# First full version: layer norm, block-sparse attention and top-2 expert FFN for 16 batches, hand-synchronised across five engines

A Trainium2 kernel in raw Bass, reviewed for correctness before it was run.

## The reference

~~~python
import numpy as np
import jax
import jax.numpy as jnp
def _softmax(x, axis=-1):
    return jax.nn.softmax(x, axis=axis)
def _gelu(x):
    return jax.nn.gelu(x, approximate=True)
def _silu(x):
    return jax.nn.silu(x)
def _sigmoid(x):
    return jax.nn.sigmoid(x)
def _layernorm(x, axis=-1, eps=1e-05):
    m = jnp.mean(x, axis=axis, keepdims=True)
    v = jnp.var(x, axis=axis, keepdims=True)
    return (x - m) / jnp.sqrt(v + eps)
def _scatter_add(tgt, idx, src, axis=0):
    return tgt.at[idx].add(src)
def _segment_sum(src, seg, n):
    return jax.ops.segment_sum(src, seg, n)
kernel_name = 'mk_prb_d1_jaxref_r8_406f87'
def setup_inputs(seed: int=0):
    np.random.seed(seed)
    _w = jnp.asarray
    def _L0_attn_setup():
        import jax, jax.numpy as jnp
        import numpy as np
        D_MODEL = 128
        H = 16
        BZ = 64
        key = jax.random.key(seed)
        ks = jax.random.split(key, 9)
        B, N = (4, 512)
        s = 1.0 / np.sqrt(D_MODEL)
        x = jax.random.normal(ks[0], (B, N, D_MODEL), jnp.float32)
        Wq = jax.random.normal(ks[1], (D_MODEL, D_MODEL), jnp.float32) * s
        Wk = jax.random.normal(ks[2], (D_MODEL, D_MODEL), jnp.float32) * s
        Wv = jax.random.normal(ks[3], (D_MODEL, D_MODEL), jnp.float32) * s
        Wo = jax.random.normal(ks[4], (D_MODEL, D_MODEL), jnp.float32) * s
        bq = jax.random.normal(ks[5], (D_MODEL,), jnp.float32) * 0.01
        bk = jax.random.normal(ks[6], (D_MODEL,), jnp.float32) * 0.01
        bv = jax.random.normal(ks[7], (D_MODEL,), jnp.float32) * 0.01
        bo = jax.random.normal(ks[8], (D_MODEL,), jnp.float32) * 0.01
        return {'x': x, 'Wq': Wq, 'bq': bq, 'Wk': Wk, 'bk': bk, 'Wv': Wv, 'bv': bv, 'Wo': Wo, 'bo': bo}
    _L0_attn_in = _L0_attn_setup()
    def _L0_ffn_setup():
        import jax, jax.numpy as jnp
        import numpy as np
        BS, L, D = (4, 256, 128)
        H, E, K = (8, 16, 2)
        HD = D // H
        I = 512 // H
        key = jax.random.key(seed)
        ks = jax.random.split(key, 10)
        s = lambda k, shp, fan: jax.random.normal(k, shp, jnp.float32) / np.sqrt(fan)
        return {'x': jax.random.normal(ks[0], (BS, L, D), jnp.float32), 'Wm': s(ks[1], (D, D), D), 'bm': jnp.zeros((D,), jnp.float32), 'expert_emb': jax.random.normal(ks[2], (HD, E), jnp.float32), 'W1': s(ks[3], (E, HD, I), HD), 'b1': jnp.zeros((E, I), jnp.float32), 'W2': s(ks[4], (E, I, HD), I), 'b2': jnp.zeros((E, HD), jnp.float32), 'Wo': s(ks[5], (D, D), D), 'bo': jnp.zeros((D,), jnp.float32)}
    _L0_ffn_in = _L0_ffn_setup()
    _d = {'L0_attn_x': _L0_attn_in['x'], 'L0_attn_Wq': _L0_attn_in['Wq'], 'L0_attn_bq': _L0_attn_in['bq'], 'L0_attn_Wk': _L0_attn_in['Wk'], 'L0_attn_bk': _L0_attn_in['bk'], 'L0_attn_Wv': _L0_attn_in['Wv'], 'L0_attn_bv': _L0_attn_in['bv'], 'L0_attn_Wo': _L0_attn_in['Wo'], 'L0_attn_bo': _L0_attn_in['bo'], 'L0_ffn_Wm': _L0_ffn_in['Wm'], 'L0_ffn_bm': _L0_ffn_in['bm'], 'L0_ffn_expert_emb': _L0_ffn_in['expert_emb'], 'L0_ffn_W1': _L0_ffn_in['W1'], 'L0_ffn_b1': _L0_ffn_in['b1'], 'L0_ffn_W2': _L0_ffn_in['W2'], 'L0_ffn_b2': _L0_ffn_in['b2'], 'L0_ffn_Wo': _L0_ffn_in['Wo'], 'L0_ffn_bo': _L0_ffn_in['bo']}
    _x0 = _d['L0_attn_x']
    _d['L0_attn_x'] = jax.random.normal(jax.random.fold_in(jax.random.key(seed), 1), (16, 512, 128), dtype=_x0.dtype)
    del _x0
    return _d
def reference(L0_attn_x, L0_attn_Wq, L0_attn_bq, L0_attn_Wk, L0_attn_bk, L0_attn_Wv, L0_attn_bv, L0_attn_Wo, L0_attn_bo, L0_ffn_Wm, L0_ffn_bm, L0_ffn_expert_emb, L0_ffn_W1, L0_ffn_b1, L0_ffn_W2, L0_ffn_b2, L0_ffn_Wo, L0_ffn_bo):
    def _L0_attn_ref(x, Wq, bq, Wk, bk, Wv, bv, Wo, bo):
        import jax, jax.numpy as jnp
        import numpy as np
        D_MODEL = 128
        H = 16
        BZ = 64
        B, N, _ = x.shape
        Dh = D_MODEL // H
        nb = N // BZ
        scale = 1.0 / jnp.sqrt(jnp.asarray(Dh, x.dtype))
        q = (x @ Wq + bq).reshape(B, N, H, Dh).transpose(0, 2, 1, 3)
        k = (x @ Wk + bk).reshape(B, N, H, Dh).transpose(0, 2, 1, 3)
        v = (x @ Wv + bv).reshape(B, N, H, Dh).transpose(0, 2, 1, 3)
        qb = q.reshape(B, H, nb, BZ, Dh)
        kb = k.reshape(B, H, nb, BZ, Dh)
        vb = v.reshape(B, H, nb, BZ, Dh)
        att0 = jnp.einsum('bhqd,bhkd->bhqk', qb[:, :, 0], k) * scale
        out0 = jnp.einsum('bhqk,bhkd->bhqd', jax.nn.softmax(att0, axis=-1), v)
        bi = jnp.arange(1, nb)
        widx = jnp.stack([bi, bi - 1, jnp.minimum(bi + 1, nb - 1)], axis=1)
        kw = kb[:, :, widx]
        vw = vb[:, :, widx]
        ones = jnp.ones_like(bi, dtype=bool)
        valid = jnp.stack([ones, ones, bi + 1 <= nb - 1], axis=1)
        att = jnp.einsum('bhnqd,bhnwkd->bhnqwk', qb[:, :, 1:], kw) * scale
        att = jnp.where(valid[None, None, :, None, :, None], att, -jnp.inf)
        p = jax.nn.softmax(att.reshape(B, H, nb - 1, BZ, 3 * BZ), axis=-1)
        p = p.reshape(B, H, nb - 1, BZ, 3, BZ)
        outw = jnp.einsum('bhnqwk,bhnwkd->bhnqd', p, vw)
        out = jnp.concatenate([out0[:, :, None], outw], axis=2)
        out = out.reshape(B, H, N, Dh).transpose(0, 2, 1, 3).reshape(B, N, D_MODEL)
        return out @ Wo + bo
    def _L0_ffn_ref(x, Wm, bm, expert_emb, W1, b1, W2, b2, Wo, bo):
        import jax, jax.numpy as jnp
        import numpy as np
        BS, L, D = (4, 256, 128)
        H, E, K = (8, 16, 2)
        HD = D // H
        I = 512 // H
        bs, L_, d = x.shape
        h = x @ Wm + bm
        t = h.reshape(bs * L_ * H, HD)
        logits = t @ expert_emb
        w = jax.nn.softmax(logits, axis=-1)
        topw, topi = jax.lax.top_k(w, K)
        hmid = jax.nn.gelu(jnp.einsum('td,edi->tei', t, W1) + b1, approximate=False)
        eo = jnp.einsum('tei,eio->teo', hmid, W2) + b2
        sel = jnp.take_along_axis(eo, topi[:, :, None], axis=1)
        comb = (sel * topw[:, :, None]).sum(axis=1)
        out = comb.reshape(bs, L_, d)
        return out @ Wo + bo
    x = L0_attn_x
    xn = _layernorm(x, axis=-1)
    x = x + _L0_attn_ref(xn, L0_attn_Wq, L0_attn_bq, L0_attn_Wk, L0_attn_bk, L0_attn_Wv, L0_attn_bv, L0_attn_Wo, L0_attn_bo) + _L0_ffn_ref(xn, L0_ffn_Wm, L0_ffn_bm, L0_ffn_expert_emb, L0_ffn_W1, L0_ffn_b1, L0_ffn_W2, L0_ffn_b2, L0_ffn_Wo, L0_ffn_bo)
    return x
_drawn_inputs = setup_inputs
def setup_inputs(seed=0):
    import zlib
    import numpy as np
    out = dict(_drawn_inputs(seed))
    spreads = {'L0_ffn_bm': (0.0, 0.1),
     'L0_ffn_b1': (0.0, 0.1),
     'L0_ffn_b2': (0.0, 0.1),
     'L0_ffn_bo': (0.0, 0.1)}
    factors = {'L0_attn_bq': 38.231, 'L0_attn_bk': 64.0, 'L0_attn_bv': 5.843, 'L0_attn_bo': 6.164}
    for name, (base, spread) in spreads.items():
        noise = np.random.default_rng([zlib.crc32(name.encode()), seed]).standard_normal(out[name].shape)
        drawn = base * np.exp(spread * noise) if base else spread * noise
        out[name] = jnp.asarray(drawn.astype(out[name].dtype))
    for name, factor in factors.items():
        out[name] = (out[name] * factor).astype(out[name].dtype)
    return out
~~~

## The kernel

A first version; none has passed the check yet.

The kernel computes x + attention(LN(x)) + FFN(LN(x)), one batch at a time, with each engine running its own program under counting semaphores. While one batch is in its attention phase, the next batch's normalisation, routing and projections are prepared. Precision-critical products (q·k, t·W1, gates) are split into three bf16 parts and stacked along the contraction axis. Softmax maxima are found in a first scoring pass and subtracted in a second pass through three extra contraction rows holding −1. FFN hidden activations, gated results and attention probabilities share one SBUF arena, and the batch loop peels its first and last trips.

~~~python
from contextlib import ExitStack
import concourse.bass as bass
from concourse import mybir
F32 = mybir.dt.float32
BF16 = mybir.dt.bfloat16
U32 = mybir.dt.uint32
ALU = mybir.AluOpType
ACT = mybir.ActivationFunctionType
AX = mybir.AxisListType
B, N, D = 16, 512, 128
P = 128
NT = N // P
AH, AD = 16, 8
NG = AH // 2
BZ = 64
NBK = N // BZ
FH, FD = 8, 16
NE, HID = 16, 64
NTILE = NE * HID // P
EPS = 1e-5
SCALE = float(AD) ** -0.5
TERMS = [(0, 0), (0, 1), (0, 2), (1, 0), (1, 1), (2, 0)]
QK_ROWS = len(TERMS) * AD
HALF = 64
FFN_ROWS = len(TERMS) * FD
GATE_ROWS = 3 * NE
BIG = 3.0e38
HEAD_ORDER = [0, 2, 4, 6, 1, 3, 5, 7]
GROUPS = FH * NTILE // 2
G_RING = 8
UNITS = [[(0, 0), (1, 128), (7, 320), (2, 512), (3, 768)], [(4, 0), (5, 256), (6, 512)]]
UNIT_WIDTH = [1024, 768]
PAIR_WIDTH = sum(UNIT_WIDTH)
def query_runs(m):
    if m < 3:
        return [(0, BZ * (m + 2))]
    last = min(m + 1, NBK - 1)
    return [(0, BZ), (BZ * (m - 1), BZ * (last - m + 2))]
def key_range(i):
    if i == 0:
        return 0, N
    return BZ * (i - 1), BZ * min(i + 2, NBK)
CHUNKS = [[(0, 0)], [(1, 0), (2, 192), (7, 384)], [(3, 0), (4, 192)], [(5, 0), (6, 192)]]
REDUCES = [[(0, 0, 1, 512)], [(1, 0, 2, 192), (7, 384, 1, 128)], [(3, 0, 2, 192)], [(5, 0, 2, 192)]]
FIRST_CHUNK_GROUP = 11
C_PREP = 3
C_USES = 1 + C_PREP + 2
S_PREP = 3
S_USES = 1 + 4 * NG + 1 + S_PREP + 1
class Count:
    def __init__(self):
        self.base, self.n = 0, 0
    def up(self, k=1):
        self.n += k
        return self.base + self.n
    @property
    def now(self):
        return self.base + self.n
def over_batches(eng, counts, prologue, body):
    prologue()
    before = [c.n for c in counts]
    body(0, True)
    per = [c.n - k for c, k in zip(counts, before)]
    with eng.Fori(1, B - 1, 1) as b:
        for c, k, p in zip(counts, before, per):
            c.base, c.n = b * p + k, 0
        body(b, True)
    for c, k, p in zip(counts, before, per):
        c.base, c.n = (B - 1) * p + k, 0
    body(B - 1, False)
def wait(eng, sem, value):
    if not (isinstance(value, int) and value <= 0):
        eng.wait_ge(sem, value)
def program(nc, x, wq, bq, wk, bk, wv, bv, wo_a, wm, bm, emb, w1b1, w2, b2, wo_f, bo_a, bo_f,
            ident_d, gate_spread_d, head_sum_d, den_spread_d, rank_d, minus_d, zero_d, out):
    with ExitStack() as ctx:
        def sb(name, shape, dt=F32):
            return ctx.enter_context(nc.sbuf_tensor(name, shape, dt))
        def ps(name, shape):
            return ctx.enter_context(nc.psum_tensor(name, shape, F32))
        def sem(name):
            return ctx.enter_context(nc.semaphore(name))
        wq_sb, wk_sb, wv_sb, wm_sb, wof_sb = (sb(n, [P, D]) for n in ("wq", "wk", "wv", "wm", "wof"))
        woa_sb = sb("woa", [P, 2, D])
        bias3 = sb("bias3", [P, 3])
        bv_sb = sb("bv", [P, D])
        bo_two = sb("bo_two", [P, 2, D])
        bo_sb = sb("bo", [P, D])
        emb_sb = sb("emb", [P, P])
        arena = sb("arena", [P, 2 * G_RING * 2 * N])
        hid = arena[:, 0:G_RING * 2 * N].rearrange("p (r a n) -> p r a n", a=2, n=N)
        gated = arena[:, G_RING * 2 * N:].rearrange("p (h n) -> p h n", n=N)
        prob = arena[:, 0:NG * PAIR_WIDTH].rearrange("p (g w) -> p g w", g=NG)
        w1raw = arena[0:FD + 1, 0:NE * HID]
        w1tmp = arena[0:FD + 1, NE * HID:2 * NE * HID]
        w1parts = arena[0:FD + 1, 2 * NE * HID:4 * NE * HID].bitcast(BF16)[:, 0:3 * NE * HID].rearrange(
            "p (c n) -> p c n", c=3)
        w1_st = sb("w1_st", [FFN_ROWS + 3, NE * HID], BF16)
        w2_sb = sb("w2", [P, NTILE, 32])
        b2_sb = sb("b2", [P, P])
        ident = sb("ident", [P, P])
        gate_spread = sb("gate_spread", [P, 4, P], BF16)
        head_sum = sb("head_sum", [P, 2, 32])
        den_spread = sb("den_spread", [P, P])
        rank = sb("rank", [P, NT * FH * NE])
        minus_half = sb("minus_half", [P, NT])
        xt = sb("xt", [P, NT, D])
        idle = sb("idle", [P, 1])
        zero_col = sb("zero_col", [P, 1])
        stats = sb("stats", [P, NT, 6])
        mean_var = sb("mean_var", [P, NT, 2])
        var_eps = sb("var_eps", [P, NT])
        rstd = sb("rstd", [P, NT])
        xn = sb("xn", [P, NT, D])
        xnT = sb("xnT", [P, N])
        q32, k32, t32, gT32 = (sb(n, [P, N]) for n in ("q32", "k32", "t32", "gT32"))
        qk_tmp, dve_tmp = sb("qk_tmp", [P, N]), sb("dve_tmp", [P, N])
        q_parts, k_parts, t_parts, g_parts = (sb(n, [P, 3, N], BF16) for n in
                                              ("q_parts", "k_parts", "t_parts", "g_parts"))
        rt = [P, NT * FH * NE]
        z, pz, c1, one1, z2, one2 = (sb(n, rt) for n in ("z", "pz", "c1", "one1", "z2", "one2"))
        top = sb("top", [P, 8, NT * FH])
        t_st = sb("t_st", [FFN_ROWS + 3, FH, N], BF16)
        g_st = sb("g_st", [P, FH // 2, N], BF16)
        q_st = sb("q_st", [P, NG, N], BF16)
        k_dg = sb("k_dg", [P, 2, NG, N], BF16)
        v_dg = sb("v_dg", [P, NBK, NG, 32])
        gates = sb("gates", [P, 2, N])
        mx = sb("mx", [P, P])
        mT32, m_tmp = sb("mT32", [NG * NBK, P]), sb("m_tmp", [NG * NBK, P])
        m_parts = sb("m_parts", [NG * NBK, 3, P], BF16)
        combT = sb("combT", [P, N])
        o_sb = sb("o_sb", [P, 2, N])
        rden = sb("rden", [P, 2, N])
        o_nrm = sb("o_nrm", [P, 2, N])
        xr = sb("xr", [P, NT, D])
        xb = sb("xb", [P, NT, D])
        y = sb("y", [P, NT, D])
        ring = ps("ring", [P, 2, 2, N])
        u_bank, g_bank, s_bank, c_bank = (ps(n, [P, N]) for n in ("u_bank", "g_bank", "s_bank", "c_bank"))
        const_in = sem("const_in")
        made = sem("made")
        w1_split = sem("w1_split")
        w1_in = sem("w1_in")
        x_in, xr_in = sem("x_in"), sem("xr_in")
        var_ready, rstd_ready, xn_ready = sem("var_ready"), sem("rstd_ready"), sem("xn_ready")
        q_split, k_split = sem("q_split"), sem("k_split")
        t_split, g_split, m_split = sem("t_split"), sem("g_split"), sem("m_split")
        t_in, g_in, qk_in, m_in = sem("t_in"), sem("g_in"), sem("qk_in"), sem("m_in")
        pz_ready = sem("pz_ready")
        gate_ready = sem("gate_ready")
        v_ready = sem("v_ready")
        ring_full, ring_free = sem("ring_full"), sem("ring_free")
        u_full, u_free = sem("u_full"), sem("u_free")
        g_full, g_free = sem("g_full"), sem("g_free")
        s_full, s_free = sem("s_full"), sem("s_free")
        c_full, c_free = sem("c_full"), sem("c_free")
        hid_ready, gated_ready, prob_ready = sem("hid_ready"), sem("gated_ready"), sem("prob_ready")
        comb_ready, o_ready, on_ready = sem("comb_ready"), sem("o_ready"), sem("on_ready")
        xb_ready, y_out = sem("xb_ready"), sem("y_out")
        dve_done, act_done, pool_done = sem("dve_done"), sem("act_done"), sem("pool_done")
        x_rows = x.rearrange("(b t p) d -> b p t d", p=P, t=NT)
        out_rows = out.rearrange("(b t p) d -> b p t d", p=P, t=NT)
        loads = [
            (wm_sb[:, :], wm), (ident[:, :], ident_d), (wq_sb[:, :], wq), (wk_sb[:, :], wk),
            (bias3[:, 0:1], bq), (bias3[:, 1:2], bk), (bias3[:, 2:3], bm), (emb_sb[:, :], emb),
            (w1raw[:, :], w1b1), (rank[:, :], rank_d.broadcast_to([P, NT * FH * NE])),
            (wv_sb[:, :], wv), (bv_sb[:, :], bv.broadcast_to([P, D])),
            (w2_sb[:, :, :], w2), (b2_sb[:, :], b2), (gate_spread[:, :, :], gate_spread_d),
            (head_sum[:, :, :], head_sum_d), (den_spread[:, :], den_spread_d),
            (wof_sb[:, :], wo_f), (woa_sb[:, :, :], wo_a),
            (bo_two[:, 0, :], bo_a.broadcast_to([P, D])), (bo_two[:, 1, :], bo_f.broadcast_to([P, D])),
        ]
        N_MADE = 7
        block = ctx.enter_context(nc.Block())
        @block.sync
        def _(sp):
            x_used, xr_used, y_seen = Count(), Count(), Count()
            q_s, k_s, t_s, g_s, m_s = Count(), Count(), Count(), Count(), Count()
            ring_seen = Count()
            counts = [x_used, xr_used, y_seen, q_s, k_s, t_s, g_s, m_s, ring_seen]
            def load_x(b):
                wait(sp, xn_ready, x_used.now)
                x_used.up()
                sp.dma_start(xt[:, :, :], x_rows[b]).then_inc(x_in, 16)
            def restack_ffn():
                sp.wait_ge(t_split, t_s.up())
                for s, (part, _) in enumerate(TERMS):
                    sp.dma_start(t_st[FD * s:FD * (s + 1), :, :], t_parts[:, part, :]).then_inc(t_in, 16)
                sp.wait_ge(g_split, g_s.up())
                for ab in range(2):
                    for part in range(3):
                        r = HALF * ab + NE * part
                        sp.dma_start(g_st[r:r + NE, :, :],
                                     g_parts[HALF * ab:HALF * (ab + 1), part, :]).then_inc(g_in, 16)
            def restack_qk():
                wait(sp, ring_full, ring_seen.now)
                for ab in range(2):
                    r = HALF * ab + QK_ROWS
                    sp.dma_start(q_st[r:r + 3, :, :], zero_d).then_inc(qk_in, 16)
                sp.wait_ge(q_split, q_s.up())
                for ab in range(2):
                    for s, (part, _) in enumerate(TERMS):
                        r = HALF * ab + AD * s
                        sp.dma_start(q_st[r:r + AD, :, :],
                                     q_parts[HALF * ab:HALF * (ab + 1), part, :]).then_inc(qk_in, 16)
                sp.wait_ge(k_split, k_s.up())
                for ab in range(2):
                    for s, (_, part) in enumerate(TERMS):
                        r = HALF * ab + AD * s
                        sp.dma_start(k_dg[r:r + AD, ab, :, :],
                                     k_parts[HALF * ab:HALF * (ab + 1), part, :]).then_inc(qk_in, 16)
            def prologue():
                y_seen.up(S_PREP)
                load_x(0)
                for dst, src in loads:
                    sp.dma_start(dst, src).then_inc(const_in, 16)
                sp.wait_ge(made, N_MADE)
                for ab in range(2):
                    r = HALF * ab + QK_ROWS
                    sp.dma_start(k_dg[r:r + 3, ab, :, :], minus_d).then_inc(w1_in, 16)
                sp.wait_ge(w1_split, 1)
                for s, (_, part) in enumerate(TERMS):
                    sp.dma_start(w1_st[FD * s:FD * (s + 1), :], w1parts[0:FD, part, :]).then_inc(w1_in, 16)
                for part in range(3):
                    r = FFN_ROWS + part
                    sp.dma_start(w1_st[r:r + 1, :], w1parts[FD:FD + 1, part, :]).then_inc(w1_in, 16)
                restack_ffn()
            def body(b, more):
                restack_qk()
                wait(sp, xb_ready, xr_used.now)
                xr_used.up()
                sp.dma_start(xr[:, :, :], x_rows[b]).then_inc(xr_in, 16)
                if more:
                    load_x(b + 1)
                sp.wait_ge(m_split, m_s.up())
                for ab in range(2):
                    for part in range(3):
                        r = HALF * ab + QK_ROWS + part
                        sp.dma_start(q_st[r:r + 1, :, :],
                                     m_parts[:, part, HALF * ab:HALF * (ab + 1)]).then_inc(m_in, 16)
                ring_seen.up(GROUPS + 2 * NG)
                if more:
                    restack_ffn()
                sp.wait_ge(s_free, y_seen.up(S_USES if more else S_USES - S_PREP))
                sp.dma_start(out_rows[b], y[:, :, :]).then_inc(y_out, 16)
            over_batches(sp, counts, prologue, body)
            sp.wait_ge(y_out, 16 * B)
        @block.gpsimd
        def _(pool):
            step = Count()
            var_s, q_s, k_s, xr_s, q_in_s, s_s, c_s = (Count() for _ in range(7))
            counts = [step, var_s, q_s, k_s, xr_s, q_in_s, s_s, c_s]
            def link(ins):
                ins.then_inc(pool_done, 1)
                pool.wait_ge(pool_done, step.up())
            def power():
                pool.wait_ge(var_ready, var_s.up())
                nc.gpsimd.tensor_tensor(rstd[:, :], var_eps[:, :], minus_half[:, :], ALU.pow).then_inc(rstd_ready, 1)
            zeros = zero_col[:, :].broadcast_to([P, N])
            def split(src, parts, done):
                link(nc.gpsimd.tensor_tensor(parts[:, 0, :], src, zeros, ALU.add))
                link(nc.gpsimd.tensor_tensor(qk_tmp[:, :], src, parts[:, 0, :], ALU.subtract))
                link(nc.gpsimd.tensor_tensor(parts[:, 1, :], qk_tmp[:, :], zeros, ALU.add))
                nc.gpsimd.tensor_tensor(parts[:, 2, :], qk_tmp[:, :], parts[:, 1, :], ALU.subtract).then_inc(done, 1)
            def split_qk(q_use, k_use):
                wait(pool, qk_in, q_in_s.now)
                q_in_s.up(26 * 16)
                pool.wait_ge(s_free, s_s.up(q_use))
                split(q32[:, :], q_parts, q_split)
                pool.wait_ge(q_split, q_s.up())
                pool.wait_ge(c_free, c_s.up(k_use))
                split(k32[:, :], k_parts, k_split)
                pool.wait_ge(k_split, k_s.up())
            def prologue():
                nc.gpsimd.memset(zero_col[:, :], 0.0).then_inc(made, 1)
                nc.gpsimd.memset(minus_half[:, :], -0.5).then_inc(made, 1)
                nc.gpsimd.memset(q_st[:, :, :].bitcast(U32), 0).then_inc(made, 1)
                nc.gpsimd.memset(k_dg[:, :, :, :].bitcast(U32), 0).then_inc(made, 1)
                pool.wait_ge(const_in, 16 * len(loads))
                pool.wait_ge(made, N_MADE)
                nc.gpsimd.tensor_tensor(bo_sb[:, :], bo_two[:, 0, :], bo_two[:, 1, :], ALU.add).then_inc(made, 1)
                pool.wait_ge(made, N_MADE + 1)
                power()
                split_qk(S_PREP, C_PREP)
            def body(b, more):
                pool.wait_ge(xr_in, xr_s.up(16))
                wait(pool, s_free, s_s.now)
                for j in range(NT):
                    ins = nc.gpsimd.tensor_tensor(xb[:, j, :], xr[:, j, :], bo_sb[:, :], ALU.add)
                ins.then_inc(xb_ready, 1)
                if more:
                    power()
                    split_qk(S_USES - 1, C_USES - 2)
                    s_s.up()
                    c_s.up(2)
            over_batches(pool, counts, prologue, body)
        @block.scalar
        def _(act):
            ring_s, l2_s, z_s, xnT_s, used = Count(), Count(), Count(), Count(), Count()
            counts = [ring_s, l2_s, z_s, xnT_s, used]
            def gate_exp(use=S_PREP - 1, later=1):
                act.wait_ge(s_free, z_s.up(use))
                z_s.up(later)
                nc.scalar.activation(pz[:, :], z[:, :], ACT.Exp).then_inc(pz_ready, 1)
            def body(b, more):
                for gi in range(GROUPS):
                    act.wait_ge(ring_full, ring_s.up())
                    if gi % 2 == 0:
                        wait(act, u_full, l2_s.now + (gi - G_RING) // 2 + 1 if gi >= G_RING else l2_s.now)
                    nc.scalar.activation(hid[:, gi % G_RING, :, :], ring[:, gi % 2, :, :], ACT.Gelu).then_inc(hid_ready, 1)
                    used.up()
                l2_s.up(2 * FH + 1)
                for g in range(NG):
                    for n in range(2):
                        act.wait_ge(ring_full, ring_s.up())
                        at = n * UNIT_WIDTH[0]
                        src = ring[:, n, :, :].rearrange("p a n -> p (a n)")[:, 0:UNIT_WIDTH[n]]
                        nc.scalar.activation(prob[:, g, at:at + UNIT_WIDTH[n]], src, ACT.Exp).then_inc(prob_ready, 1)
                    if more and g == 3:
                        gate_exp(S_USES - 2, 2)
            over_batches(act, counts, gate_exp, body)
        @block.vector
        def _(dve):
            step = Count()
            x_s, r_s, sf, cf, uf, gf, pz_s = (Count() for _ in range(7))
            m_s, t_s, g_s, t_in_s, g_in_s, m_in_s, xb_s, y_s, comb_s, v_s, o_s = (Count() for _ in range(11))
            counts = [step, x_s, r_s, sf, cf, uf, gf, pz_s, m_s, t_s, g_s, t_in_s, g_in_s, m_in_s, xb_s, y_s,
                      comb_s, v_s, o_s]
            def link(ins):
                ins.then_inc(dve_done, 1)
                dve.wait_ge(dve_done, step.up())
            def split(src, parts, tmp, done):
                link(nc.vector.tensor_copy(parts[:, 0, :], src))
                link(nc.vector.tensor_tensor(tmp, src, parts[:, 0, :], ALU.subtract))
                link(nc.vector.tensor_copy(parts[:, 1, :], tmp))
                nc.vector.tensor_tensor(parts[:, 2, :], tmp, parts[:, 1, :], ALU.subtract).then_inc(done, 1)
            def norm_stats():
                dve.wait_ge(x_in, x_s.up(16))
                for j in range(NT):
                    ins = nc.vector.bn_stats(stats[:, j, :], xt[:, j, :])
                link(ins)
                nc.vector.tensor_copy(idle[:, :], bias3[:, 0:1])
                for j in range(NT):
                    ins = nc.vector.bn_aggr(mean_var[:, j, :], stats[:, j, :])
                link(ins)
                nc.vector.tensor_scalar(var_eps[:, :], mean_var[:, :, 1], EPS, None, ALU.add).then_inc(var_ready, 1)
            def normalise():
                dve.wait_ge(rstd_ready, r_s.up())
                for j in range(NT):
                    ins = nc.vector.tensor_scalar(xn[:, j, :], xt[:, j, :], mean_var[:, j, 0:1], rstd[:, j:j + 1],
                                                  ALU.subtract, ALU.mult)
                ins.then_inc(xn_ready, 1)
            def take_xnT():
                dve.wait_ge(s_full, sf.up())
                nc.vector.tensor_copy(xnT[:, :], s_bank[:, :]).then_inc(s_free, 1)
            def take_t():
                dve.wait_ge(c_full, cf.up())
                nc.vector.tensor_scalar(t32[:, :], c_bank[:, :], bias3[:, 2:3], None, ALU.add).then_inc(c_free, 1)
                dve.wait_ge(c_free, cf.now)
                wait(dve, t_in, t_in_s.now)
                t_in_s.up(16 * len(TERMS))
                split(t32[:, :], t_parts, dve_tmp[:, :], t_split)
                dve.wait_ge(t_split, t_s.up())
            def take_q():
                dve.wait_ge(s_full, sf.up())
                nc.vector.tensor_scalar(q32[:, :], s_bank[:, :], bias3[:, 0:1], SCALE, ALU.add, ALU.mult).then_inc(s_free, 1)
            def take_k():
                dve.wait_ge(c_full, cf.up())
                nc.vector.tensor_scalar(k32[:, :], c_bank[:, :], bias3[:, 1:2], None, ALU.add).then_inc(c_free, 1)
            R = NT * FH // 4
            def by_expert(t):
                return t[:, :].rearrange("p (r e h) -> p r h e", r=R, h=4)
            def per_head(k, spread=True):
                v = top[:, k, :].rearrange("p (r h) -> p r h", h=4)
                return v.unsqueeze(3).broadcast_to([P, R, 4, NE]) if spread else v
            def route():
                dve.wait_ge(s_full, sf.up())
                zp = s_bank[:, :].rearrange("p (r e h) -> p r h e", r=R, h=4)
                link(nc.vector.tensor_reduce(per_head(0, False), zp, AX.X, ALU.max))
                nc.vector.tensor_tensor(by_expert(z), zp, per_head(0), ALU.subtract).then_inc(s_free, 1)
                dve.wait_ge(s_free, sf.now)
                for n, (zz, one) in enumerate([(z, one1), (z2, one2)]):
                    if n == 0:
                        link(nc.vector.scalar_tensor_tensor(c1[:, :], z[:, :], 0.0, rank[:, :], ALU.is_equal, ALU.mult))
                    else:
                        link(nc.vector.scalar_tensor_tensor(z2[:, :], one1[:, :], -BIG, z[:, :], ALU.mult, ALU.add))
                        link(nc.vector.tensor_reduce(per_head(1, False), by_expert(z2), AX.X, ALU.max))
                        link(nc.vector.tensor_tensor(by_expert(one2), by_expert(z2), per_head(1), ALU.is_equal))
                        link(nc.vector.tensor_tensor(c1[:, :], one2[:, :], rank[:, :], ALU.mult))
                    link(nc.vector.tensor_reduce(per_head(2 + n, False), by_expert(c1), AX.X, ALU.max))
                    link(nc.vector.tensor_tensor(by_expert(one), by_expert(c1), per_head(2 + n), ALU.is_equal))
                link(nc.vector.tensor_tensor(c1[:, :], one1[:, :], one2[:, :], ALU.add))
                dve.wait_ge(pz_ready, pz_s.up())
                link(nc.vector.tensor_reduce(per_head(4, False), by_expert(pz), AX.X, ALU.add))
                link(nc.vector.reciprocal(top[:, 5, :], top[:, 4, :]))
                link(nc.vector.tensor_tensor(z2[:, :], pz[:, :], c1[:, :], ALU.mult))
                nc.vector.tensor_tensor(by_expert(c1), by_expert(z2), per_head(5), ALU.mult).then_inc(gate_ready, 1)
            def take_gates():
                dve.wait_ge(c_full, cf.up())
                nc.vector.tensor_copy(gT32[:, :], c_bank[:, :]).then_inc(c_free, 1)
                dve.wait_ge(c_free, cf.now)
                wait(dve, g_in, g_in_s.now)
                g_in_s.up(16 * 6)
                split(gT32[:, :], g_parts, dve_tmp[:, :], g_split)
                dve.wait_ge(g_split, g_s.up())
            def take_v():
                dve.wait_ge(s_full, sf.up())
                for m in range(NBK):
                    for ab in range(2):
                        rows = slice(HALF * ab, HALF * (ab + 1))
                        src = s_bank[rows, m * HALF:(m + 1) * HALF].rearrange("p (g d) -> p g d", d=AD)
                        bias = bv_sb[rows, HALF * ab:HALF * (ab + 1)].rearrange("p (g d) -> p g d", d=AD)
                        ins = nc.vector.tensor_tensor(v_dg[rows, m, :, 16 * ab:16 * ab + AD], src, bias, ALU.add)
                ins.then_inc(s_free, 1)
            def take_max(g, c):
                dve.wait_ge(s_full, sf.up())
                for i, col, n, width in REDUCES[c]:
                    at = g * NBK + i
                    ins = nc.vector.tensor_reduce(mx[:, at:at + n],
                                                  s_bank[:, col:col + n * width].rearrange("p (n w) -> p n w", n=n),
                                                  AX.X, ALU.max)
                ins.then_inc(s_free, 1)
            def take_mT():
                rows = slice(0, NG * NBK)
                dve.wait_ge(s_full, sf.up())
                nc.vector.tensor_copy(mT32[:, :], s_bank[rows, 0:P]).then_inc(s_free, 1)
                dve.wait_ge(s_free, sf.now)
                wait(dve, m_in, m_in_s.now)
                m_in_s.up(16 * 6)
                split(mT32[:, :], m_parts, m_tmp[:, :], m_split)
                dve.wait_ge(m_split, m_s.up())
            def gate_half(n):
                dve.wait_ge(g_full, gf.up())
                nc.vector.tensor_copy(gates[:, n % 2, :], g_bank[:, :]).then_inc(g_free, 1)
                dve.wait_ge(g_free, gf.now)
                dve.wait_ge(u_full, uf.up())
                nc.vector.tensor_tensor(gated[:, n, :], u_bank[:, :], gates[:, n % 2, :], ALU.mult).then_inc(u_free, 1)
            def take_comb():
                dve.wait_ge(c_full, cf.up())
                nc.vector.tensor_copy(combT[:, :], c_bank[:, :]).then_inc(c_free, 1)
            def take_o(grp):
                bank, full, free, cnt = ((u_bank, u_full, u_free, uf), (g_bank, g_full, g_free, gf))[grp]
                dve.wait_ge(full, cnt.up())
                nc.vector.tensor_copy(o_sb[:, grp, :], bank[:, :]).then_inc(free, 1)
            def normalise_o(grp):
                dve.wait_ge(c_full, cf.up())
                nc.vector.reciprocal(rden[:, grp, :], c_bank[:, :]).then_inc(c_free, 1)
                dve.wait_ge(c_free, cf.now)
                nc.vector.tensor_tensor(o_nrm[:, grp, :], o_sb[:, grp, :], rden[:, grp, :], ALU.mult).then_inc(on_ready, 1)
            def finish():
                dve.wait_ge(xb_ready, xb_s.up())
                wait(dve, y_out, y_s.now)
                y_s.up(16)
                dve.wait_ge(s_full, sf.up())
                ins = nc.vector.tensor_tensor(y[:, :, :].rearrange("p t d -> p (t d)"), s_bank[:, :],
                                              xb[:, :, :].rearrange("p t d -> p (t d)"), ALU.add)
                ins.then_inc(s_free, 1)
            def prologue():
                nc.vector.memset(t_st[:, :, :], 1.0).then_inc(made, 1)
                nc.vector.memset(g_st[:, :, :].bitcast(U32), 0).then_inc(made, 1)
                nc.vector.memset(v_dg[:, :, :, :], 0.0).then_inc(made, 1)
                nc.vector.memset(mx[:, :], 0.0)
                dve.wait_ge(made, N_MADE)
                for ab in range(2):
                    rows = slice(HALF * ab, HALF * (ab + 1))
                    ins = nc.vector.memset(v_dg[rows, :, :, 16 * ab + AD:16 * ab + AD + 1], 1.0)
                link(ins)
                dve.wait_ge(const_in, 16 * len(loads))
                norm_stats()
                split(w1raw[:, :], w1parts, w1tmp[:, :], w1_split)
                normalise()
                take_xnT()
                take_t()
                route()
                take_q()
                take_gates()
                take_k()
            def body(b, more):
                half = 0
                chunk = 0
                take_v()
                for gi in range(GROUPS + 3):
                    while chunk < 4 * NG and gi < GROUPS and FIRST_CHUNK_GROUP + chunk // 2 <= gi:
                        take_max(chunk // 4, chunk % 4)
                        chunk += 1
                    if gi >= 3 and gi % 2 == 1 or gi == GROUPS + 2:
                        pass
                    if gi % 2 == 1 and gi >= 3:
                        gate_half(half)
                        half += 1
                    if gi == FIRST_CHUNK_GROUP + 2 * NG:
                        take_mT()
                assert half == 2 * FH
                take_comb()
                if more:
                    norm_stats()
                    normalise()
                    take_xnT()
                    take_t()
                    route()
                    take_q()
                    take_gates()
                    take_k()
                take_o(0)
                normalise_o(0)
                take_o(1)
                normalise_o(1)
                finish()
            over_batches(dve, counts, prologue, body)
        @block.tensor
        def _(pe):
            mm = nc.tensor.matmul
            xn_s, s_uses, c_uses, u_uses, g_uses, ring_uses = (Count() for _ in range(6))
            gate_s, hid_s, prob_s, gated_s, t_in_s, g_in_s, qk_s, m_s, o_s, on_s, y_s = (Count() for _ in range(11))
            counts = [xn_s, s_uses, c_uses, u_uses, g_uses, ring_uses, gate_s, hid_s, prob_s, gated_s, t_in_s, g_in_s,
                      qk_s, m_s, o_s, on_s, y_s]
            def claim(free, uses):
                wait(pe, free, uses.now)
                uses.up()
            def turn_xn():
                pe.wait_ge(xn_ready, xn_s.up())
                claim(s_free, s_uses)
                for j in range(NT):
                    ins = nc.tensor.transpose(s_bank[:, j * P:(j + 1) * P], xn[:, j, :], ident[:, :])
                ins.then_inc(s_full, 1)
            def project(weight, bank, free, uses, full):
                claim(free, uses)
                mm(bank[:, :], weight[:, :], xnT[:, :], start=True, stop=True).then_inc(full, 1)
            def project_t():
                wait(pe, s_free, s_uses.now)
                project(wm_sb, c_bank, c_free, c_uses, c_full)
            def logits():
                wait(pe, c_free, c_uses.now)
                claim(s_free, s_uses)
                for j in range(NT):
                    ins = mm(s_bank[:, j * P:(j + 1) * P], t32[:, j * P:(j + 1) * P], emb_sb[:, :], start=True, stop=True)
                ins.then_inc(s_full, 1)
            def turn_gates():
                pe.wait_ge(gate_ready, gate_s.up())
                claim(c_free, c_uses)
                for j in range(NT):
                    ins = nc.tensor.transpose(c_bank[:, j * P:(j + 1) * P], c1[:, j * P:(j + 1) * P], ident[:, :])
                ins.then_inc(c_full, 1)
            def values():
                claim(s_free, s_uses)
                for m in range(NBK):
                    for ab in range(2):
                        ins = mm(s_bank[HALF * ab:HALF * (ab + 1), m * HALF:(m + 1) * HALF],
                                 xnT[:, m * BZ:(m + 1) * BZ], wv_sb[:, HALF * ab:HALF * (ab + 1)], start=True, stop=True)
                ins.then_inc(s_full, 1)
            def score_chunk(g, c):
                claim(s_free, s_uses)
                for i, col in CHUNKS[c]:
                    lo, hi = key_range(i)
                    for ab in range(2):
                        ins = mm(s_bank[HALF * ab:HALF * (ab + 1), col:col + hi - lo],
                                 q_st[:, g, i * BZ:(i + 1) * BZ], k_dg[:, ab, g, lo:hi], start=True, stop=True)
                ins.then_inc(s_full, 1)
            def turn_max():
                claim(s_free, s_uses)
                nc.tensor.transpose(s_bank[:, 0:P], mx[:, :], ident[:, :]).then_inc(s_full, 1)
            def hidden(gi):
                claim(ring_free, ring_uses) if False else None
                h = HEAD_ORDER[gi // 4]
                for a in range(2):
                    t = 2 * (gi % 4) + a
                    ins = mm(ring[:, gi % 2, a, :], w1_st[:, t * P:(t + 1) * P], t_st[:, h, :], start=True, stop=True)
                ins.then_inc(ring_full, 1)
            def second(n):
                h, u = HEAD_ORDER[n // 2], n % 2
                claim(g_free, g_uses)
                mm(g_bank[:, :], gate_spread[0:HALF + GATE_ROWS, 2 * (h % 2) + u, :], g_st[0:HALF + GATE_ROWS, h // 2, :],
                   start=True, stop=True).then_inc(g_full, 1)
                claim(u_free, u_uses)
                pe.wait_ge(hid_ready, hid_s.now + 2 * (n + 1))
                for a in range(4):
                    t = 4 * u + a
                    slot = (2 * n + a // 2) % G_RING
                    ins = mm(u_bank[32 * a:32 * (a + 1), :], w2_sb[:, t, :], hid[:, slot, a % 2, :], start=True, stop=True)
                ins.then_inc(u_full, 1)
            def combine(group):
                pe.wait_ge(u_free, u_uses.now)
                for u in range(2):
                    for q in range(4):
                        ins = mm(c_bank[32 * q:32 * (q + 1), :], head_sum[:, group, :], gated[:, 8 * group + 2 * q + u, :],
                                 start=False, stop=(group == 1 and u == 1), skip_group_check=True)
                return ins
            def shifted(g, n):
                wait(pe, prob_ready if g or n else ring_free, 0)
                for m, col in UNITS[n]:
                    for lo, width in query_runs(m):
                        bank, c0 = col // N, col % N
                        for ab in range(2):
                            ins = mm(ring[HALF * ab:HALF * (ab + 1), n, bank, c0:c0 + width],
                                     k_dg[:, ab, g, m * BZ:(m + 1) * BZ], q_st[:, g, lo:lo + width],
                                     start=True, stop=True)
                        col += width
                ins.then_inc(ring_full, 1)
            def attend(grp, ms, first, last):
                bank = (u_bank, g_bank)[grp]
                for m in ms:
                    for lo, width in query_runs(m):
                        n = next(k for k in range(2) if m in [a for a, _ in UNITS[k]])
                        col = dict(UNITS[n])[m] + n * UNIT_WIDTH[0]
                        off = 0 if lo == 0 else BZ
                        for q in range(4):
                            ins = mm(bank[32 * q:32 * (q + 1), lo:lo + width], v_dg[:, m, 4 * grp + q, :],
                                     prob[:, 4 * grp + q, col + off:col + off + width],
                                     start=(m == 0), stop=(m == NBK - 1), skip_group_check=True)
                if last:
                    ins.then_inc((u_full, g_full)[grp], 1)
            def spread_den(grp):
                wait(pe, (u_free, g_free)[grp], (u_uses, g_uses)[grp].now)
                claim(c_free, c_uses)
                mm(c_bank[:, :], den_spread[:, :], o_sb[:, grp, :], start=True, stop=True).then_inc(c_full, 1)
            def project_out():
                claim(s_free, s_uses)
                pe.wait_ge(on_ready, on_s.up(2))
                for j in range(NT):
                    tok = slice(j * P, (j + 1) * P)
                    mm(s_bank[:, tok], combT[:, tok], wof_sb[:, :], start=True, stop=False)
                    for grp in range(2):
                        ins = mm(s_bank[:, tok], o_nrm[:, grp, tok], woa_sb[:, grp, :], start=False, stop=(grp == 1))
                ins.then_inc(s_full, 1)
            def prologue():
                pe.wait_ge(const_in, 16 * len(loads))
                pe.wait_ge(made, N_MADE)
                turn_xn()
                project_t()
                logits()
                project(wq_sb, s_bank, s_free, s_uses, s_full)
                turn_gates()
                project(wk_sb, c_bank, c_free, c_uses, c_full)
                pe.wait_ge(w1_in, 16 * 11)
            def body(b, more):
                values()
                pe.wait_ge(t_in, t_in_s.up(16 * len(TERMS)))
                claim(c_free, c_uses)
                mm(c_bank[:, :], b2_sb[:, :], gT32[:, :], start=True, stop=False, skip_group_check=True)
                half, chunk = 0, 0
                for gi in range(GROUPS + 3):
                    if gi < GROUPS:
                        if gi < 2:
                            wait(pe, prob_ready, prob_s.now)
                        else:
                            pe.wait_ge(hid_ready, hid_s.now + gi - 1)
                        hidden(gi)
                    if gi == 2:
                        pe.wait_ge(g_in, g_in_s.up(16 * 6))
                    if gi == FIRST_CHUNK_GROUP:
                        pe.wait_ge(qk_in, qk_s.up(16 * 26))
                    while chunk < 4 * NG and gi < GROUPS and FIRST_CHUNK_GROUP + chunk // 2 <= gi:
                        score_chunk(chunk // 4, chunk % 4)
                        chunk += 1
                        if chunk % 2 == 1:
                            break
                    if gi % 2 == 1 and gi >= 3:
                        second(half)
                        half += 1
                    while chunk < 4 * NG and gi < GROUPS and FIRST_CHUNK_GROUP + chunk // 2 <= gi:
                        score_chunk(chunk // 4, chunk % 4)
                        chunk += 1
                    if gi == FIRST_CHUNK_GROUP + 2 * NG:
                        turn_max()
                    if gi == 21:
                        pe.wait_ge(u_free, u_uses.now)
                        combine(0)
                hid_s.up(GROUPS)
                combine(1).then_inc(c_full, 1)
                pe.wait_ge(m_in, m_s.up(16 * 6))
                for g in range(NG):
                    for n in range(2):
                        if g == 0:
                            pe.wait_ge(hid_ready, hid_s.now + n - 1)
                        else:
                            pe.wait_ge(prob_ready, prob_s.now + 2 * g + n - 1)
                        shifted(g, n)
                    if more:
                        if g == 0:
                            turn_xn()
                        if g == 1:
                            project_t()
                        if g == 2:
                            logits()
                        if g == 3:
                            project(wq_sb, s_bank, s_free, s_uses, s_full)
                        if g == 6:
                            turn_gates()
                        if g == 7:
                            project(wk_sb, c_bank, c_free, c_uses, c_full)
                    if g >= 4:
                        if g == 4:
                            pe.wait_ge(prob_ready, prob_s.now + 8)
                            claim(u_free, u_uses)
                        attend(0, [2 * (g - 4), 2 * (g - 4) + 1], g == 4, g == 7)
                claim(g_free, g_uses)
                pe.wait_ge(prob_ready, prob_s.up(2 * NG))
                attend(1, range(NBK), True, True)
                spread_den(0)
                spread_den(1)
                project_out()
            over_batches(pe, counts, prologue, body)
def kernel(**inputs):
    import ml_dtypes as _ml
    import numpy as _np
    import concourse.bacc as _bacc
    from concourse import mybir as _mybir
    from concourse.bass_utils import run_bass_kernel_spmd as _run
    a = {k: _np.asarray(v) for k, v in inputs.items()}
    f32 = _np.float32
    def pair_cols(w):
        return w.reshape(-1, NG, 2, AD).transpose(0, 2, 3, 1).reshape(-1, D)
    wv = a["L0_attn_Wv"].reshape(D, NG, 2, AD).transpose(0, 2, 1, 3).reshape(D, D)
    bv = a["L0_attn_bv"].reshape(NG, 2, AD).transpose(1, 0, 2).reshape(1, D)
    wo_a = _np.zeros((4, 2, 16, 2, D), f32)
    wo_a[:, :, :AD] = a["L0_attn_Wo"].reshape(2, 4, 2, AD, D).transpose(1, 2, 3, 0, 4)
    wm = a["L0_ffn_Wm"].reshape(D, FH, FD).transpose(0, 2, 1).reshape(D, D)
    bm = a["L0_ffn_bm"].reshape(FH, FD).T.reshape(D, 1)
    emb = _np.zeros((FD, FH // 2, 2, 2, NE, FH // 2), f32)
    b2 = _np.zeros((2, NE, FH // 2, FH // 2, 2, FD), f32)
    for hp in range(FH // 2):
        for ab in range(2):
            emb[:, hp, ab, ab, :, hp] = a["L0_ffn_expert_emb"]
            b2[ab, :, hp, hp, ab, :] = a["L0_ffn_b2"]
    w1b1 = _np.concatenate([a["L0_ffn_W1"].transpose(1, 0, 2).reshape(FD, NE * HID),
                            a["L0_ffn_b1"].reshape(1, NE * HID)])
    w2 = _np.zeros((2, HID, NTILE, 2, FD), f32)
    for k in range(2):
        w2[k, :, :, k, :] = a["L0_ffn_W2"].reshape(NTILE, 2, HID, FD)[:, k].transpose(1, 0, 2)
    gate_spread = _np.zeros((2, HALF, 2, 2, NE // 2, FD), _ml.bfloat16)
    for ab in range(2):
        for part in range(3):
            for e in range(NE):
                gate_spread[ab, NE * part + e, ab, e // 8, e % 8, :] = 1
    head_sum = _np.zeros((NE // 2, FD, 2, 2, FD), f32)
    for o in range(FD):
        for ab in range(2):
            head_sum[:, o, ab, ab, o] = 1
    den_spread = _np.zeros((8, 16, 8, 16), f32)
    for k in range(8):
        den_spread[k, AD, k, :] = 1
    arrays = {
        "x": a["L0_attn_x"].reshape(B * N, D),
        "wq": pair_cols(a["L0_attn_Wq"]), "bq": pair_cols(a["L0_attn_bq"]).reshape(D, 1),
        "wk": pair_cols(a["L0_attn_Wk"]), "bk": pair_cols(a["L0_attn_bk"]).reshape(D, 1),
        "wv": wv, "bv": bv, "wo_a": wo_a.reshape(P, 2, D), "wm": wm, "bm": bm,
        "emb": emb.reshape(P, P), "w1b1": w1b1, "w2": w2.reshape(P, NTILE, 32), "b2": b2.reshape(P, P),
        "wo_f": a["L0_ffn_Wo"], "bo_a": a["L0_attn_bo"].reshape(1, D), "bo_f": a["L0_ffn_bo"].reshape(1, D),
        "ident": _np.eye(P, dtype=f32), "gate_spread": gate_spread.reshape(P, 4, P),
        "head_sum": head_sum.reshape(P, 2, 32), "den_spread": den_spread.reshape(P, P),
        "rank": _np.tile(_np.repeat(_np.arange(NE, 0, -1, dtype=f32), FH // 2), 2 * NT).reshape(1, NT * FH * NE),
        "minus": _np.full((3, NG * N), -1, _ml.bfloat16),
        "zero": _np.zeros((3, NG * N), _ml.bfloat16),
    }
    nc = _bacc.Bacc("TRN2", target_bir_lowering=False, num_devices=1)
    feed, args = {}, []
    for name, v in arrays.items():
        v = _np.ascontiguousarray(v)
        feed[f"in_{name}"] = v
        args.append(nc.dram_tensor(f"in_{name}", v.shape, _mybir.dt.from_np(v.dtype), kind="ExternalInput").ap())
    args.append(nc.dram_tensor("out_0", (B * N, D), _mybir.dt.from_np(_np.dtype("float32")), kind="ExternalOutput").ap())
    program(nc, *args)
    r = _run(nc, [feed], core_ids=[0])
    return r.results[0]["out_0"].reshape(B, N, D)
~~~

## The check

The check is the build for the chip, then a run in the instruction-level simulator with its race detector on. The run must end, and the outputs must be finite and agree with the reference within bounds. The ways it can end:

A. it passes
B. a data race: two accesses to the same memory (SBUF, PSUM or DRAM) that nothing orders, a PSUM bank conflict among them
C. a semaphore race: a wait that different increments can meet, or an increment or clear that is not ordered with a wait and can change what the wait sees
D. deadlock or hang: instructions wait on each other for ever, whether the build finds the cycle, the simulator stops, or the run times out
E. NaN or inf turns up in an output or on the way
F. wrong values: finite, but they differ from the reference by more than the check allows
G. a read of memory that was never written or still holds another tile's data, or an access out of bounds
H. the build refuses the kernel: no space, an operand or instruction that the hardware rules do not allow, or a check of the builder such as low-precision accumulation
I. the chip stops the program with an error

## The review, before the run

**Space.** SBUF adds up to about 195.9 KB per partition, against roughly 208 KiB usable. PSUM is `ring` (4 banks) plus four single banks, exactly 8.

**s_bank.** PE claims per batch are values 1, chunks 32, max 1, prep 3 and output 1, which is 38 = `S_USES`; the prologue adds 3.
- Other engines wait by position: ACT on 36 (logits), Pool on 37 (q), SP on 38 (finish). All match PE order.
- The last batch has 35, and SP uses `S_USES - S_PREP`.

**c_bank.** Claims per batch are comb, t, gates, k, den0 and den1, which is 6. Pool waits on the 4th, then `c_s.up(2)`. The b2 matmul opens the bank with `start=True`; nothing but `combine(0)` writes it until `combine(1)`.

**u_bank and g_bank.** 16 halves plus one attend give 17 each. ACT's `l2_s.up(2 * FH + 1)` agrees. Reuse of hid slot gi%8 waits for `second((gi-8)//2)`.

**ring.** 32 + 16 = 48 per batch, matching SP's `ring_seen.up(GROUPS + 2 * NG)`. `hidden(gi)` waits for gelu gi−2. `shifted(0,n)` waits for hid 31 or 32. Later units wait for prob 2g+n−1. All name the slot's previous reader.

**Arena overlay.** `prob` covers all of hid and gated 0–11.
- ACT's first Exp waits on `ring_full` from `shifted`. In PE order that follows `combine(1)`, which waited for every `u_free`.
- In the next batch, Gelu and `gate_half` wait on PE instructions that come after both attends.
- The W1 staging area is released by PE's wait on `w1_in` of 16*11; 2+6+3 DMAs are issued.

**DMA buffers.**
- qk_in: 2+12+12 = 26 per batch.
- t_in, g_in and m_in: 6 each per batch.
- Each `*_parts` buffer is rewritten only after its own DMA count.
- q_st and k_dg are rewritten after all of the previous batch's `shifted`.
- t_st is rewritten after t_split, which follows `project_t` and hence every `hidden`.
- The m rows follow turn_max, so the first pass sees zeros.
- Pool's qk_in wait has no ordering against the next batch's zero-row DMAs. Those start only after PE saw the full earlier count, so they cannot stand in for missing increments.

**Same-engine hazards.** Each DVE read-after-write in `route`, `split`, `gate_half` and `normalise_o` has a link, a wait on its own semaphore, or a path through PE. Pool's splits do the same. q32 and k32 are rewritten only after qk_in → PE → `s_full`.

**Deadlock.** `gate_exp` sits after Exp g=3 and needs logits, issued by PE at g=2. PE reaches g=4 on prob 8. `turn_gates` at g=6 needs pz, which is already possible. At gi=21, PE issues chunk 21 before waiting for half 9, matching DVE's order. SP loads x(b+1) before it waits on m_split. No cycle was found.

**Accumulation.** In `attend`, only m=0 sets start, over columns 0–127 of each quadrant. The Trainium skill's PSUM page says start clears the bits of the whole bank in that quadrant. Columns first reached by m≥1 therefore overwrite and later ones add. `UNITS` tile 1024 and 768 columns without crossing a bank, and all 512 queries are covered.

**Layouts.** pair_cols (ab,d,g), emb columns (ab,e,hp), gate_spread, w2 rows, head_sum, wo_a and the m-row order were each traced, and all agree. Query block 7 sees keys 6 and 7 only, as in the reference. Padding rows of q_st, k_dg, g_st, v_dg and mx are cleared; t_st's last rows stay 1.

**Numerics.** `-BIG + z` stays finite, softmax sums are at least about 1, and every denominator is positive. Ties resolve to the lowest expert through `rank`. A near-tie between second and third expert could flip one token; among 65,536 choices well under one flip is expected.

**Least trust.** The reshaping SBUF-to-SBUF DMAs, such as `t_st[FD * s:FD * (s + 1), :, :]` from `t_parts[:, part, :]`. These go from [128,512] to [16,8,512] and rely on equal element counts rather than equal shapes. The pages do not say whether the builder accepts that. Pool's `ALU.pow` and fp32 matmuls into 32-partition column tiles are lesser build risks.

A 0.59, B 0.08, C 0.04, D 0.04, E 0.02, F 0.08, G 0.03, H 0.11, I 0.01

Forecast: A

## The result

The version passed the check.

## Why

The run settles that build, race detector and comparison all accepted this version. No earlier try or run with a part left out is shown, so each "would have" below is read from the code and not run.

**Counting by position.** `s_bank` is released 38 times in a full batch: values 1, chunks 32, max 1, xnT 1, logits 1, q 1, output 1.
- ACT waits for release 36 through `gate_exp(S_USES - 2, 2)`.
- Pool waits for 37 through `split_qk(S_USES - 1, C_USES - 2)`.
- SP waits for 38, or 35 in the last batch.

Had Pool waited for 36, the logits' release would have let it read `q32` while `take_q` could still be writing it.

**Interleaving at gi = 21.** Two chunks per group from gi = 11 give chunks 20 and 21 here, and `second` from gi = 3 on odd groups gives half 9.
- PE order is chunk 20, `second(9)`, chunk 21, then `pe.wait_ge(u_free, u_uses.now)`.
- DVE order is both `take_max` calls, then `gate_half(9)`.

With PE's wait placed between `second(9)` and chunk 21, PE would wait for `gate_half(9)`, which stands behind DVE's wait for chunk 21. Neither could move.

**Preparation inside attention.** ACT runs `gate_exp` after its Exp pair for g = 3. PE needs the result at `turn_gates` for g = 6, before `shifted(7, n)`. Had `gate_exp` come after g = 7's Exps, PE would wait at `turn_gates` for ACT, and ACT for a `ring_full` that PE issues later.

**Shared arena.** `prob` takes 8 × 1792 = 14336 floats. It covers all 8192 floats of `hid` and `gated` 0 to 11. The first Exp waits on `ring_full` from `shifted`, which PE issues after every `second` and both `combine` calls. `combine` itself begins with `pe.wait_ge(u_free, u_uses.now)`. Without that line, `combine(1)` could read `gated` 15 before DVE wrote it.

**PSUM ring.** `pe.wait_ge(hid_ready, hid_s.now + gi - 1)` means Gelu gi − 2, the last reader of that slot, has finished. One less would show only Gelu gi − 3.

**Rows of q_st.** The three extra rows of each half carry the previous batch's maxima until SP zeroes them, which SP does only after `wait(sp, ring_full, ring_seen.now)`. PE waits for `qk_s.up(16 * 26)`: 2 zero, 12 q and 12 k transfers. A count of 24 would let the first pass read rows still being written. The maxima's own transfers start after `turn_max`, hence after every chunk.

**Accumulation.** `attend` uses `start=(m == 0)`, and `query_runs(0)` is a single run, so each 32-partition quadrant is started once. Per the Trainium skill's PSUM page, start clears the bits of the whole bank in the quadrants written. Columns 128 to 511 are then overwritten at first touch and added to later. Start on every m would have cleared bits under sums still being built, giving wrong values.

**Numbers.** Each denominator is a sum of exponentials of scores less their own row's maximum, so it stays near or above 1. `den_spread` copies it to all 16 rows of a slot, so `rden` has no zero divisor.

**Not settled.** A pass does not show the error margin, how near any second and third expert came to a tie, or whether another seed would pass. It also does not show which waits are redundant. The `prob_ready` wait before `hidden(0)` looks covered already by the one before `attend(1)`, but leaving it out was not run.

## On a chip

No chip run is shown. Exp and Gelu on the chip are table fits with error budgets of 400 and 4 ulp (skill page on activation tables). The choice of experts is made from the logits in `z`, which neither function feeds, so these tables do not move it. Nothing shown tells whether the DMAs between unequal shapes, such as `t_st[FD * s:FD * (s + 1), :, :]` from `t_parts[:, part, :]`, or Pool's `ALU.pow`, behave on the chip as they do in the simulator. On trn2 a DMA takes the SBUF partition from dim 0 alone, and an SBUF-side pattern that steps partitions in a later dim mis-addresses; whether the builder splits that [128, 512] source into such a pattern is not shown.

## The review in hindsight

The forecast was right. Its most concrete support was counting releases of `s_bank` and `c_bank` in PE's issue order, then checking other engines' positional waits against that order: on `s_bank` 36 for ACT, 37 for Pool, 38 for SP, with 35 in the last batch, and on `c_bank` the 4th for Pool. The arena argument was also closed by a specific chain, `ring_full` from `shifted` after `combine(1)`, instead of by trust in the layout.

The place given least trust, the reshaping SBUF-to-SBUF DMAs, was a fair doubt. It could not be closed from the pages, and the pass answers it for the builder and the simulator.

One claim had no working behind it: "well under one flip is expected" among 65,536 expert choices. No gap between the second and third logit and no size of the logit error was estimated. The pass shows only that no damaging flip occurred on the inputs used. The same-engine paragraph is also a summary: it asserts that each read-after-write is covered and does not list the pairs.

## What to carry to other kernels

Where several engines share one semaphore by position, list the releases in the producer's code order and check each waiter's constant against that list, with the peeled first and last trips counted separately. Where two engines interleave two streams, write both orders side by side at the trip with the extra wait. Where buffers overlay one another, name the instruction whose completion proves the last old reader is done. For accumulation in a shared PSUM bank, count starts per bank and quadrant, since on trn2 a start clears the bits of the whole bank there.
